# A change to a kernel

A Trainium2 kernel in raw Bass. Each change is traced through the code before it is run; then its result is given, and at the end why.

## The inputs

From the reference program:

~~~python
kernel_name = 'mk_macaron_d1_jaxref_r8_58b2b0'
~~~

The reference program's inputs, by name, type and shape:

~~~text
L0_attn_x: float32 [32, 256, 128]
L0_attn_Wq: float32 [128, 128]
L0_attn_bq: float32 [128]
L0_attn_Wk: float32 [128, 128]
L0_attn_bk: float32 [128]
L0_attn_Wv: float32 [128, 128]
L0_attn_bv: float32 [128]
L0_attn_gamma: float32 [128]
L0_attn_beta: float32 [128]
L0_ffn_k0: bool [256, 512]
L0_ffn_k1: bool [512, 512]
L0_ffn_k2: bool [512, 128]
L0_ffn_s0: float32 []
L0_ffn_s1: float32 []
L0_ffn_s2: float32 []
~~~

## The kernel

This version passes the check below. Parts that the changes do not touch are left out, as marked.

~~~python
import numpy as np
from contextlib import ExitStack
import concourse.bass as bass
from concourse import mybir
from concourse.alu_op_type import AluOpType as ALU
F32 = mybir.dt.float32
F16 = mybir.dt.float16
U8 = mybir.dt.uint8
ACT = mybir.ActivationFunctionType
AX = mybir.AxisListType
RMAX = bass.bass_isa.ReduceOp.max
P = 128
SEQ = 256
TILE = 512
TT = TILE // P
# ... lines 16 to 27 left out
HIDDEN = 512
KC = HIDDEN // P
EPS = 1e-5
XN_SCALE = 2.0 ** 8
# ... lines 32 to 35 left out
FFN_OUT = 0.5 * 2 * 2 / (XN_SCALE * W0_UNIT / 2 * W1_UNIT)
# ... lines 37 to 50 left out
Z_USES = 10
# ... lines 52 to 61 left out
AT_STATS_B_ONE = ((20, 20, 21, 21), 22)
HEAD_PIECES = 10
AT_STATS_SOLO = (27, 28)
AT_STATS_TAIL, AT_STATS_TAIL_ALONE, AT_STATS_TAIL_EARLY = (18, 30), (16, 28), (11, 22)
FIRST_IN_STEP = (0, 3)
FFN_IN = {2: 0, 3: 1, 4: 2, 5: 3}
FFN_MID = tuple((6 + n, 2 * n, 2 * n + 2) for n in range(8))
FFN_MID_DONE = {7: 0, 9: 1, 11: 2, 13: 3}
FFN_OUT_AT = {14: (0, 1), 15: (2, 3)}
# ... lines 71 to 79 stand in the diff
        self.t, self.par, self.cur, self.prev, self.prep = t, par, cur, prev, prep
        self.ffn_a, self.ffn_b = ffn_a, ffn_b
        self.pace = pace
        self.next_a, self.next_b = next_a, next_b
        self.own_contexts = own_contexts
        self.stats_a = cur and ffn_a is not None
        self.vector_b = t <= 1
        self.at = AT_OWN_LAST if own_contexts else AT_ZERO if not prev else AT_ALONE if pace else AT
        names = [n for n in self.at if (n in PREP_USES and prep) or (n in ("CT0", "CT1") and prev)]
        self.misc = {n: misc_base + i for i, n in enumerate(sorted(names, key=self.at.get))}
def macaron_layer(nc, x, wq, bq, wk, bk, wv, bv, gamma, beta, k0, k1, k2, s0, s1, s2, out):
    tokens = x.shape[0] * x.shape[1]
    TILES = tokens // TILE
    x_flat = x.rearrange("n s d -> (n s d)")
    out_flat = out.rearrange("n s d -> (n s d)")
    with ExitStack() as ctx:
        def sb(name, shape, dt=F32):
            return ctx.enter_context(nc.sbuf_tensor(name, shape, dt))
        def bank(name):
            return ctx.enter_context(nc.psum_tensor(name, [P, TILE], F32))
# ... lines 100 to 102 left out
        ident16 = sb("ident16", [P, P], F16)
        lane_order = sb("lane_order", [P, P])
        k0_raw = sb("k0_raw", [P, 2, HIDDEN], U8)
        k1_raw = sb("k1_raw", [P, KC, HIDDEN], U8)
        k2_raw = sb("k2_raw", [P, KC, P], U8)
        w0 = sb("w0", [P, HIDDEN], F16)
        w0_diff = sb("w0_diff", [P, HIDDEN], F16)
        w1 = sb("w1", [P, KC, HIDDEN], F16)
        w2 = sb("w2", [P, KC, P], F16)
# ... lines 112 to 116 left out
        ffn_scale = sb("ffn_scale", [P, 1])
# ... lines 118 to 133 left out
        wt_hi = sb("wt_hi", [P, 3, P], F16)
        wt_lo = sb("wt_lo", [P, 3, P], F16)
# ... lines 136 to 141 left out
        x0 = sb("x0", [P, TT, P])
        x1 = [sb(f"x1_{i}", [P, TT, P]) for i in range(2)]
        x2 = [sb(f"x2_{i}", [P, TT, P]) for i in range(2)]
        x3 = sb("x3", [P, TT, P])
        ffn_bn = sb("ffn_bn", [P, TT, 6])
        ffn_mv = sb("ffn_mv", [P, TT, 2])
        ffn_xc = sb("ffn_xc", [P, TT, P])
        ffn_ve = sb("ffn_ve", [P, TT])
        ffn_rs = sb("ffn_rs", [P, TT])
        ffn_xn = sb("ffn_xn", [P, TT, P])
        solo_bn = sb("solo_bn", [P, TT, 6])
        solo_mv = sb("solo_mv", [P, TT, 2])
        solo_ve = sb("solo_ve", [P, TT])
        solo_rs = sb("solo_rs", [P, TT])
        ffn_hi = sb("ffn_hi", [P, 9, TILE], F16)
        ffn_lo = sb("ffn_lo", [P, 9, TILE], F16)
        att_bn = sb("att_bn", [P, TT, 6])
        att_mv = sb("att_mv", [P, TT, 2])
        att_xc = sb("att_xc", [P, TT, P])
        att_ve = sb("att_ve", [P, TT])
        att_rs = sb("att_rs", [P, TT])
        att_xn = [sb(f"att_xn{i}", [P, TT, P]) for i in range(2)]
        att_hi = sb("att_hi", [P, TILE], F16)
        att_lo = sb("att_lo", [P, TILE], F16)
        qk_hi = [sb(f"{n}_hi", [P, TILE], F16) for n in "qk"]
        qk_lo = [sb(f"{n}_lo", [P, TILE], F16) for n in "qk"]
        q_rows = [sb(f"q_rows{i}", [P, GROUPS, TILE], F16) for i in range(2)]
        k_rows = [sb(f"k_rows{i}", [P, GROUPS, TILE], F16) for i in range(2)]
# ... lines 170 to 173 left out
        max_parts = sb("max_parts", [P, 2 * LANES, 2, 2], F16)
        max_rows = sb("max_rows", [4 * LANES, SEQ], F16)
        no_max = sb("no_max", [P, TILE], F16)
        probs = [sb(f"probs{i}", [P, LANES, TILE]) for i in range(PROBS)]
# ... lines 178 to 183 left out
        tail_xc = sb("tail_xc", [P, 2, P])
        tail_ve = sb("tail_ve", [P, 2])
        tail_rs = sb("tail_rs", [P, 2])
        tail_n = sb("tail_n", [P, 2, P])
        tail_g = sb("tail_g", [P, 2, P])
        xn_bv = [sb(f"xn_bv{i}", [P, TT, P]) for i in range(2)]
        x1_beta = [sb(f"x1_beta{i}", [P, TT, P]) for i in range(2)]
        ps_z = [bank(f"ps_z{i}") for i in range(2)]
        ps_s = ctx.enter_context(nc.psum_tensor("ps_s", [P, 2, TILE], F32))
# ... lines 193 to 198 stand in the diff
        s_k_in = [sem(f"k{i}_loaded") for i in range(3)]
        s_most = sem("w_most_steps")
        s_proj_in = sem("projections_loaded")
        s_norm_in = sem("gamma_beta_bv_loaded")
        s_tile1 = sem("tile1_loaded")
        s_x0 = sem("x0_loaded")
        s_out = sem("out_stored")
        s_const = sem("consts_made")
        s_vfill = [sem(f"v_cols{i}_filled") for i in range(2)]
# ... lines 208 to 229 left out
        s_x2 = sem("x2_done")
        s_base = sem("tail_base_done")
        q_mv, q_rs, q_xn = sem("solo_mv_done"), sem("solo_rstd_steps"), sem("solo_xn_done")
        q_full = [sem(f"solo{n}_full") for n in range(len(SOLO_BANKS))]
        q_hi = [sem(f"solo{n}_hi_made") for n in range(len(SOLO_BANKS))]
        q_lo = [sem(f"solo{n}_lo_made") for n in range(len(SOLO_BANKS))]
        s_vec = sem("vector_norm_steps")
        T = TILES
        def first_ffn(tile):
            return tile - 1 if tile <= 3 else 2 * tile - 5
        def second_ffn(tile):
            return 2 * tile + 4 if tile <= T - 5 else T + tile - 1
        def full(t, r):
            return Iteration(t, r, ffn_a=second_ffn(t - 2), ffn_b=first_ffn(t + 2),
                             next_b=first_ffn(t + 3) if t + 3 < T else None, misc_base=6 * t + 2)
# ... lines 245 to 247 left out
        LOOP_FROM, LOOP_TO = 2, TILES - 2
        tail = [Iteration(T - 2, 0, ffn_a=second_ffn(T - 4), misc_base=6 * (T - 2) + 2, pace=PACE_ALONE),
                Iteration(T - 1, 1, prep=False, ffn_a=second_ffn(T - 3), misc_base=6 * (T - 1) + 2,
                          pace=PACE_LAST, own_contexts=True)]
        L, L_PAR, L_USE = T - 1, (T - 1) % 2, 6 * (T - 1) + 4
        FFN_OF_L3 = second_ffn(T - 3)
# ... lines 254 to 305 left out
        def at_least(eng, s, n):
            if not isinstance(n, int) or n > 0:
# ... lines 308 to 310 left out
        def _(sp):
            def start_of(t):
                return t * (TILE * P) if isinstance(t, int) else sp.snap(t * (TILE * P))
            def tile_rows(flat, start):
                return flat[bass.ds(start, TILE * P)].rearrange("(b p a d) -> p b a d", b=2, p=P, a=2)
            def load_x(start):
                sp.dma_start(x0[:].rearrange("p (b a) d -> p b a d", b=2), tile_rows(x_flat, start)).then_inc(s_x0, 16)
            def store_x3(start):
                sp.dma_start(tile_rows(out_flat, start), x3[:].rearrange("p (b a) d -> p b a d", b=2)).then_inc(s_out, 16)
            def spread(par, lo, hi):
                for n in range(lo, hi):
                    if n < Q_SPREADS:
                        src = (qk_hi[0], qk_hi[0], qk_lo[0], no_max)[n]
                        sp.dma_start(q_rows[par][n::SLOTS, :, :], src[:]).then_inc(s_spread, 16)
                    else:
                        part = n - Q_SPREADS
                        sp.dma_start(k_rows[par][part::SLOTS, :, :],
                                     (qk_lo if part == 1 else qk_hi)[1][:]).then_inc(s_spread, 16)
            def place_max(t, par, hb):
                sp.wait_ge(mt_free, 4 * t + hb + 1)
                b, g0 = hb // 2, 2 * (hb % 2)
                sp.dma_start(q_rows[par][PARTS::ROWS // 2, g0:g0 + 2, b * SEQ:(b + 1) * SEQ],
                             max_rows[:]).then_inc(s_mrows, 16)
            load_x(start_of(0))
            for i, scale in enumerate((s0, s1, s2)):
                sp.dma_start(s_raw[:, i:i + 1], scale.partition_broadcast(P)).then_inc(s_ffn_in, 16)
            for i, w in enumerate((wq, wk, wv)):
                sp.dma_start(w_raw[:, i, :], w).then_inc(s_proj_in, 16)
            for i, b in enumerate((bq, bk, bv)):
                sp.dma_start(b_raw[:, i:i + 1], b.rearrange("(n a) -> n a", a=1)).then_inc(s_proj_in, 16)
            sp.dma_start(x3[:].rearrange("p (b a) d -> p b a d", b=2), tile_rows(x_flat, start_of(1))).then_inc(s_tile1, 16)
            for dst, src in ((gamma_b, gamma), (beta_b, beta), (bv_b, bv)):
                sp.dma_start(dst[:], src.partition_broadcast(P)).then_inc(s_norm_in, 16)
            sp.wait_ge(s_const, CONST_NORM)
            spread(0, PARTS, Q_SPREADS)
            sp.wait_ge(q_lo[SOLO_FIRST], Z_USES)
            load_x(start_of(2))
            sp.wait_ge(m_hi, 2)
            spread(0, 0, 2)
            sp.wait_ge(m_free, 2)
            spread(0, 2, PARTS)
            sp.wait_ge(s_kfill[1], 1)
            def steps(it):
                t, par = it.t, it.par
                if t - 1 >= 2:
                    start = start_of(t - 3)
                    sp.wait_ge(z_free, Z_USES * (second_ffn(t - 3) + 1))
                    store_x3(start)
# ... lines 359 to 362 left out
                if not it.prev:
                    place_max(t, par, 0)
                    place_max(t, par, 1)
                    sp.wait_ge(m_free, it.misc["K"] + 1)
                    spread(1 - par, 0, SPREADS)
                if it.next_b is not None:
                    start = start_of(t + 3)
                    sp.wait_ge(z_free, Z_USES * (it.ffn_b + 1))
                    load_x(start)
                if it.prep and it.prev:
                    sp.wait_ge(m_free, it.misc["K"] + 1)
                    sp.wait_ge(t_full, PAIRS * t + 1)
                    spread(1 - par, 0, SPREADS_FIRST)
                if it.cur and it.prev:
                    place_max(t, par, 1)
                if it.prep and it.prev:
                    spread(1 - par, SPREADS_FIRST, SPREADS)
                if it.cur:
                    place_max(t, par, 2)
            run(sp, steps)
            sp.wait_ge(z_free, Z_USES * (FFN_OF_L3 + 1))
            store_x3(start_of(T - 3))
# ... lines 385 to 393 stand in the diff
            g.memset(ident[:], 0.0).then_inc(s_const, 1)
            g.memset(ident16[:], 0.0).then_inc(s_const, 1)
            pool.wait_ge(s_const, 2)
            for m in (ident, ident16):
                g.affine_select(out=m[:], in_=m[:], compare_op=ALU.not_equal, fill=1.0, base=0,
                                pattern=[[-1, P]], channel_multiplier=1).then_inc(s_const, 1)
            g.memset(minus_half[:], -0.5).then_inc(s_const, 1)
            g.memset(plus_half[:], 0.5).then_inc(s_const, 1)
# ... lines 402 to 410 left out
            def normalize(dst, src, mv, xc, ve, rs, n, steps_done, k, done):
                shape = [P, n, P]
                g.tensor_tensor(ve[:], mv[:, :, 1], eps[:, 0:n], ALU.add).then_inc(steps_done, 1)
                g.tensor_tensor(xc[:], src, mv[:, :, 0:1].broadcast_to(shape), ALU.subtract)
# ... lines 415 to 417 left out
                g.tensor_tensor(dst, xc[:], rs[:].unsqueeze(2).broadcast_to(shape), ALU.mult).then_inc(done, 1)
            def inverse_deviation(rs, ve, mv, n, steps_done, k):
                g.tensor_tensor(ve[:], mv[:, :, 1], eps[:, 0:n], ALU.add).then_inc(steps_done, 1)
                pool.wait_ge(steps_done, k + 1)
                g.tensor_tensor(rs[:], ve[:], minus_half[:, 0:n], ALU.pow).then_inc(steps_done, 1)
            def solo_deviation(n):
                pool.wait_ge(q_mv, n + 1)
                inverse_deviation(solo_rs, solo_ve, solo_mv, TT, q_rs, 2 * n)
            def ffn_norm(f, src):
                at_least(pool, z_full, Z_USES * f - (Z_USES - 1))
                pool.wait_ge(f_mv, f + 1)
                normalize(ffn_xn[:], src[:], ffn_mv, ffn_xc, ffn_ve, ffn_rs, TT, f_rs, 2 * f, f_xn)
# ... lines 430 to 451 left out
            def tail_norm(t, b, par):
# ... lines 453 to 459 left out
                g.tensor_tensor(x2[par][:, 2 * b:2 * b + 2, :], tail_g[:], x1_beta[par][:, 2 * b:2 * b + 2, :],
                                ALU.add).then_inc(s_x2, 1)
            def tail_base(t, par):
                at_least(pool, s_x2, 2 * (t - 1))
# ... lines 464 to 468 left out
            solo_deviation(SOLO_FIRST)
# ... lines 470 to 474 left out
            pool.wait_ge(q_full[SOLO_FIRST], 1)
            ffn_norm(0, x3)
# ... lines 477 to 484 left out
            ffn_norm(first_ffn(2), x0)
            def steps(it):
# ... lines 487 to 499 left out
                elif it.stats_a and not alone:
                    ffn_norm(it.ffn_a, x2[par])
# ... lines 502 to 519 left out
                if it.next_b is not None and not it.vector_b:
                    ffn_norm(it.next_b, x0)
                elif it.next_b is not None and not it.prev:
                    ffn_deviation(it.next_b)
                if it.prev:
                    tail_norm(t - 1, 1, 1 - par)
                if it.own_contexts:
                    solo_deviation(SOLO_BEFORE_LAST)
            run(pool, steps)
# ... lines 529 to 537 stand in the diff
                return ps_z[use % 2]
            def ffn_transpose(f):
                if f == 0:
                    pe.wait_ge(q_lo[SOLO_FIRST], 5)
                at_least(pe, z_free, Z_USES * f - 1)
                pe.wait_ge(f_xn, f + 1)
                for i in range(TT):
                    last = pe.transpose(bank_of(0)[:, i * P:(i + 1) * P], ffn_xn[:, i, :], ident[:])
                last.then_inc(z_full, 1)
            def ffn_in(f, m):
                if f == 0 and m == 0:
                    pe.wait_ge(q_lo[SOLO_FIRST], Z_USES)
                pe.wait_ge(z_free, Z_USES * f + 1 + max(0, m - 1))
                o = bank_of(1 + m)
                pe.matmul(o[:], w0[:, m * P:(m + 1) * P], ffn_hi[:, 0, :], start=True, stop=False)
                pe.matmul(o[:], w0[:, m * P:(m + 1) * P], ffn_lo[:, 0, :], start=False, stop=True).then_inc(z_full, 1)
            def ffn_mid(f, n):
                m, k = n // KC, n % KC
                o = bank_of(5 + m)
                pe.wait_ge(z_free, Z_USES * f + max(2 + k, 4 + m))
                w = w1[:, k, m * P:(m + 1) * P]
                pe.matmul(o[:], w, ffn_hi[:, 1 + k, :], start=(k == 0), stop=False)
                last = pe.matmul(o[:], w, ffn_lo[:, 1 + k, :], start=False, stop=(k == KC - 1))
                if k == KC - 1:
                    last.then_inc(z_full, 1)
            def ffn_out(f, i, k):
                o = bank_of(9)[:, i * P:(i + 1) * P]
                if i == 0:
                    pe.wait_ge(z_free, Z_USES * f + max(6 + k, 8))
                pe.matmul(o, ffn_hi[:, 5 + k, i * P:(i + 1) * P], w2[:, k, :], start=(i == 0 and k == 0),
                          stop=False)
                last = pe.matmul(o, ffn_lo[:, 5 + k, i * P:(i + 1) * P], w2[:, k, :], start=False,
                                 stop=(i == TT - 1 and k == KC - 1))
                if i == TT - 1 and k == KC - 1:
# ... lines 572 to 576 left out
                    ffn_in(f, FFN_IN[s])
                for at, lo, hi in FFN_MID:
                    if s == at:
                        for n in range(lo, hi):
                            ffn_mid(f, n)
                for k in FFN_OUT_AT.get(s, ()):
                    for i in range(TT):
                        ffn_out(f, i, k)
            def solo_bank(n, use):
# ... lines 586 to 613 stand in the diff
            def misc_wait(use):
                at_least(pe, m_free, use)
                at_least(pe, mt_free, last_max["m"])
                uses_done[0] = use + 1
            def att_transpose(t, par, use):
                misc_wait(use)
                pe.wait_ge(a_xn, t + 1)
                for i in range(TT):
                    last = pe.transpose(ps_m[:, i * P:(i + 1) * P], att_xn[par][:, i, :], ident[:])
# ... lines 623 to 648 left out
            def scores(par, p, i, a):
                b, g, j = pair_of(p)
                r = slice(ROWS * (j + i), ROWS * (j + i + 1))
# ... lines 652 to 658 left out
            def shifted(par, p, i, a):
                b, g, _ = pair_of(p)
                j = softmax_lane(p) + i
                r = slice(ROWS * j, ROWS * (j + 1))
# ... lines 663 to 707 left out
            def max_transpose(t, hb):
# ... lines 709 to 716 left out
                for a in range(2):
                    last = pe.transpose(o[:].bitcast(F16)[0:4 * LANES, 2 * SEQ + a * P:2 * SEQ + (a + 1) * P],
# ... lines 719 to 722 left out
            def project_weights():
                pe.wait_ge(s_setd, SETD_FIT)
                pe.wait_ge(q_lo[SOLO_FIRST], 3)
                for i, order in enumerate((lane_order, lane_order, ident)):
# ... lines 727 to 735 left out
            n = SOLO_FIRST
            warm(WARM_UP)
            solo_transpose(n)
            warm(WARM_BETWEEN)
            pe.wait_ge(s_w1, 1)
            for m in range(KC):
                solo_in(n, m)
            pe.wait_ge(s_w1, 2)
            for k in range(KC):
                for m in range(KC):
                    solo_mid(n, k, m)
                if k == 0:
                    pe.wait_ge(s_setd, SETD_BOUND)
                    pe.transpose(solo_bank(n, 1)[0:3, 0:P], w_inv[:], ident[:]).then_inc(s_most, 1)
                elif k == 1:
                    pe.wait_ge(s_setd, SETD_DIAG)
                    pe.matmul(solo_bank(n, 1)[:, P:P + 3], ones[0:3, :], w_diag[0:3, :], start=True, stop=True).then_inc(s_most, 1)
# ... lines 753 to 755 left out
            for k in range(KC):
                solo_out(n, k)
            for s in range(1, HEAD_PIECES):
                what = FIRST.get(s)
                if what == "LNT":
                    pe.wait_ge(q_lo[SOLO_FIRST], 9)
# ... lines 762 to 803 left out
            def last_shifted(s):
                p = HALF // 2 + s
                if p % (HB // 2) == 0:
                    pe.wait_ge(s_mrows, 16 * (4 * L + p // (HB // 2) + 1))
                if s == 1:
                    pe.wait_ge(s_max, PAIRS * (L + 1))
                else:
                    pe.wait_ge(s_exp, PAIRS * L + (p if s == 0 else p - 1))
                b, g, _ = pair_of(p)
                for a in range(2):
                    for i in range(2):
                        r = slice(ROWS * (softmax_lane(p) + i), ROWS * (softmax_lane(p) + i + 1))
                        c = b * SEQ + a * P
                        last = pe.matmul((ps_s if s % 2 else ps_t)[:, i, a * SEQ:(a + 1) * SEQ], k_rows[L_PAR][r, g, c:c + P],
                                         q_rows[L_PAR][r, g, b * SEQ:(b + 1) * SEQ], start=True, stop=True)
                last.then_inc(t_full, 1)
            n = SOLO_BEFORE_LAST
            for s in range(HALF // 2):
                last_shifted(s)
                if s == 0:
                    context(L, L_PAR, 3)
                elif s == 1:
                    max_transpose(L, 3)
                elif s == 2:
                    context_transpose(L, 0, L_USE)
                elif s == 3:
                    context(L, L_PAR, 4)
                    pe.wait_ge(z_free, Z_USES * (FFN_OF_L3 + 1))
                    solo_transpose(n)
                elif s == 4:
                    solo_in(n, 0)
                elif s == 5:
                    context(L, L_PAR, 5)
                    solo_in(n, 1)
                elif s == 6:
                    solo_in(n, 2)
            context(L, L_PAR, 6)
            solo_in(n, 3)
            context(L, L_PAR, 7)
# ... lines 843 to 867 stand in the diff
            def z_split(f, use):
                act.wait_ge(z_full, Z_USES * f + use + 1)
                a_.activation(ffn_hi[:, use, :], ps_z[use % 2][:], ACT.Relu if use else ACT.Copy,
                              scale=1.0 if use else XN_SCALE).then_inc(z_hi, 1)
            def ffn_piece(f, s):
                if s == 0:
                    z_split(f, 0)
                elif s in FFN_IN:
                    z_split(f, 1 + FFN_IN[s])
                elif s in FFN_MID_DONE:
# ... lines 878 to 884 stand in the diff
                a_.activation(att_hi[:], ps_m[:], ACT.Copy, scale=XN_SCALE).then_inc(m_hi, 1)
            def qk_split(w, use, o=ps_m):
                act.wait_ge(m_full, use + 1)
                a_.activation(qk_hi[w][:], o[:], ACT.Identity, bias=b_fit[:, w:w + 1]).then_inc(m_hi, 1)
            def v_copy(t, par, use):
                act.wait_ge(m_full, use + 1)
                at_least(act, c_full, 2 * GROUPS * (t - 1))
                a_.activation(v_cols[par][:].rearrange("p t h c -> p (t h) c")[:, :, 0:HD],
                              ps_m[:].rearrange("p (n i) -> p n i", i=HD), ACT.Copy,
                              scale=v_unscale[:, 0:1]).then_inc(m_free, 1)
            def exps(t, p, o=ps_t):
# ... lines 896 to 901 left out
                a_.activation(probs[n % PROBS][:, j:j + 2, :], o[:], ACT.Exp,
                              scale=score_scale[:, 0:1]).then_inc(s_exp, 1)
            def copy_max(t, hb):
# ... lines 905 to 907 left out
                a_.activation(max_rows[:], o[:].bitcast(F16)[0:4 * LANES, 2 * SEQ:3 * SEQ], ACT.Copy).then_inc(mt_free, 1)
            def context_copy(t, grp):
                if grp % 2:
                    act.wait_ge(c_full, 2 * GROUPS * t + grp + 1)
                    a_.activation(ctx_t[:, grp // 2, :], ps_c[:, 0:SEQ], ACT.Copy).then_inc(c_free, 1)
            for dst, src, i in zip((k0_raw, k1_raw, k2_raw), (k0, k1, k2), s_k_in):
                a_.dma_start(dst[:], src.rearrange("(c p) n -> p c n", p=P)).then_inc(i, 16)
            act.wait_ge(s_setd, SETD_W0)
            a_.activation(w0[:], w0_diff[:], ACT.Copy, scale=w0_scale[:, 0:1]).then_inc(s_w1, 1)
            n = SOLO_FIRST
            solo_split(n, 0)
            act.wait_ge(s_k_in[1], 16)
            act.wait_ge(s_setd, SETD_W1)
            a_.activation(w1[:], k1_raw[:], ACT.Identity, bias=w1_scale[:, 1:2], scale=w1_scale[:, 0:1]).then_inc(s_w1, 1)
            act.wait_ge(q_hi[n], 2)
            for use in range(2, 9):
                solo_split(n, use)
            act.wait_ge(s_wt, 1)
            a_.activation(wt_hi[:].rearrange("p i n -> p (i n)"), ps_s[:, 0, 0:3 * P], ACT.Copy).then_inc(s_wthi, 1)
            ffn_piece(0, 0)
            for s in range(1, HEAD_PIECES):
# ... lines 929 to 934 left out
                elif what == "K":
# ... lines 936 to 938 left out
                    for part in (0, 2):
                        a_.dma_start(k_rows[0][part::SLOTS, :, :], qk_hi[1][:]).then_inc(s_spread, 16)
                    act.wait_ge(m_free, 3)
                    a_.dma_start(k_rows[0][1::SLOTS, :, :], qk_lo[1][:]).then_inc(s_spread, 16)
# ... lines 943 to 978 left out
            for s in range(HALF // 2):
                exps(L, HALF // 2 + s, ps_s if s % 2 else ps_t)
                if s == 0:
                    context_copy(L, 3)
                elif s == 1:
                    copy_max(L, 3)
                elif s == 6:
                    context_copy(L, 5)
            n = SOLO_BEFORE_LAST
            act.wait_ge(q_hi[n], 3)
# ... lines 989 to 999 stand in the diff
            done = [0]
            def step(ins):
                done[0] += 1
                ins.then_inc(s_setd, 1)
            def so_far():
                dve.wait_ge(s_setd, done[0])
            def setup_signs():
                dve.wait_ge(s_k_in[0], 16)
# ... lines 1008 to 1027 left out
            def setup_scales():
                dve.wait_ge(s_k_in[2], 16)
                step(v.tensor_scalar(score_tmp[:], s_tmp[:, 2:3], s_tmp[:, 3:4], FFN_OUT, ALU.mult, ALU.mult))
                step(v.tensor_scalar(w2[:], k2_raw[:], 2.0, -1.0, ALU.mult, ALU.add))
                so_far()
                step(v.tensor_tensor(ffn_scale[:], score_tmp[:], s_raw[:, 2:3], ALU.mult))
# ... lines 1034 to 1041 left out
            def setup_most():
                dve.wait_ge(s_most, 1)
                step(v.tensor_reduce(w_top[0:3, :], solo_banks["z1"][0:3, 0:P], AX.X, ALU.max))
# ... lines 1045 to 1047 left out
            def setup_fit():
                dve.wait_ge(s_most, 2)
                step(v.tensor_scalar(w_norm[:], solo_banks["z1"][:, P:P + 3], 1e-30, None, ALU.max))
# ... lines 1051 to 1055 left out
                for i in range(3):
                    last = v.tensor_scalar(w_fit[:, i, :], w_raw[:, i, :], w_factor[:, i:i + 1], 1.0 / XN_SCALE,
# ... lines 1058 to 1071 left out
            def stats(src, bn, n, bn_done):
                for i in range(n):
                    last = v.bn_stats(bn[:, i, :], src[:, i, :])
                last.then_inc(bn_done, 1)
            def mean_var(bn, mv, n, mv_done):
                for i in range(n):
                    last = v.bn_aggr(mv[:, i, :], bn[:, i, :])
                last.then_inc(mv_done, 1)
            def ffn_stats(src):
                stats(src, ffn_bn, TT, f_bn)
# ... lines 1082 to 1086 left out
            def z_rest(f, use):
                dve.wait_ge(z_hi, 9 * f + use + 1)
                if use:
                    v.scalar_tensor_tensor(out=ffn_lo[:, use, :], in0=ps_z[use % 2][:], scalar=0.0,
                                           in1=ffn_hi[:, use, :], op0=ALU.max, op1=ALU.subtract).then_inc(z_free, 1)
                else:
                    v.scalar_tensor_tensor(out=ffn_lo[:, 0, :], in0=ps_z[0][:], scalar=XN_SCALE,
                                           in1=ffn_hi[:, 0, :], op0=ALU.mult, op1=ALU.subtract).then_inc(z_free, 1)
            def ffn_residual(f, src, dst, stored=None, based=None):
                dve.wait_ge(z_full, Z_USES * f + Z_USES)
                if based is not None:
                    dve.wait_ge(s_base, based)
                if stored is not None:
                    at_least(dve, s_out, 16 * stored)
                v.scalar_tensor_tensor(out=dst[:].rearrange("p t d -> p (t d)"), in0=ps_z[1][:],
                                       scalar=ffn_scale[:, 0:1], in1=src[:].rearrange("p t d -> p (t d)"),
                                       op0=ALU.mult, op1=ALU.add).then_inc(z_free, 1)
            def ffn_piece(f, s, src, dst, stored=None, based=None):
# ... lines 1105 to 1108 left out
                elif s in FFN_MID_DONE:
                    z_rest(f, 5 + FFN_MID_DONE[s])
                elif s == FFN_RESIDUAL:
                    ffn_residual(f, src, dst, stored, based)
            vec_done = [0]
            def vec_step(ins):
                vec_done[0] += 1
                ins.then_inc(s_vec, 1)
# ... lines 1117 to 1137 stand in the diff
                scale_rows(ffn_xn, src, ffn_mv, ffn_rs, TT).then_inc(f_xn, 1)
            def att_apply(t, par):
                dve.wait_ge(a_rs, 2 * t + 2)
# ... lines 1141 to 1160 stand in the diff
                    if when[i] == s:
                        last = v.bn_stats(bn[:, i, :], src[:, i, :])
                if s == when[-1]:
                    last.then_inc(bn_done, 1)
            def att_stats(par, f):
                dve.wait_ge(z_free, Z_USES * (f + 1))
                stats(x1[par], att_bn, TT, a_bn)
            def att_mean_var_wait(t):
                at_least(dve, a_xn, t)
                dve.wait_ge(a_bn, t + 1)
            def att_rest(t):
                dve.wait_ge(m_hi, 3 * t + 1)
                v.scalar_tensor_tensor(out=att_lo[:], in0=ps_m[:], scalar=XN_SCALE, in1=att_hi[:],
# ... lines 1174 to 1189 left out
                dve.wait_ge(m_full, use + 1)
                v.reciprocal(den[:], contexts_by_head()[:, :, :, HD]).then_inc(s_den, 1)
            def context_norm(t, b):
                dve.wait_ge(s_den, 2 * t + b + 1)
                at_least(dve, s_y, 2 * t + b)
                v.tensor_tensor(ctx_n[:].rearrange("p a (h i) -> p a h i", i=HD), contexts_by_head()[:, :, :, 0:HD],
                                den[:].unsqueeze(3).broadcast_to([P, 2, HEADS, HD]), ALU.mult).then_inc(m_free, 1)
            def tail_stats(t, b):
                dve.wait_ge(s_y, 2 * t + b + 1)
# ... lines 1199 to 1205 stand in the diff
            setup_squares()
            solo_rest(n, 0)
            solo_split(n, 1)
            solo_rest(n, 1)
            setup_bound()
            for use in range(2, 5):
                solo_rest(n, use)
            setup_most()
            setup_scales()
            dve.wait_ge(s_tile1, 16)
            ffn_stats(x3)
# ... lines 1217 to 1219 left out
            for use in range(5, 9):
                solo_rest(n, use)
            ffn_piece(0, 0, x3, x1[1])
            solo_residual(n, x0, x1[0])
            dve.wait_ge(q_lo[n], Z_USES)
# ... lines 1225 to 1229 left out
            for s in range(1, HEAD_PIECES):
# ... lines 1231 to 1237 left out
                ffn_piece(0, s, x3, x1[1])
                if s == 6:
                    dve.wait_ge(s_x0, 16 * 2)
                    ffn_stats(x0)
                    ffn_mean_var_wait(first_ffn(2))
                    ffn_mean_var(first_ffn(2))
            def steps(it):
                t, par = it.t, it.par
                for s in range(UNITS):
# ... lines 1247 to 1261 left out
                    if s == 0 and t - 1 >= 2:
                        ffn_residual(second_ffn(t - 3), x2[1 - par], x3, stored=t - 3)
# ... lines 1264 to 1267 left out
                    for f, second, piece in pieces:
                        if second:
                            ffn_piece(f, piece, x2[par], x3, stored=t - 2)
                        elif f == 0:
                            ffn_piece(f, piece, x3, x1[1])
                        else:
                            ffn_piece(f, piece, x0, x1[par], based=t + 1)
# ... lines 1275 to 1282 left out
                    if it.own_contexts and s == AT_STATS_SOLO[1]:
                        dve.wait_ge(z_full, Z_USES * it.ffn_a + 1)
                        solo_norm(SOLO_BEFORE_LAST, x2[1 - par])
# ... lines 1286 to 1303 left out
                    if it.pace and it.stats_a and s == AT_NORM_A_ALONE[it.own_contexts]:
                        ffn_apply(it.ffn_a, x2[par])
                    if it.vector_b and s == stats_b[1] + AFTER_STATS_B[t]:
                        ffn_apply(it.next_b, x0)
# ... lines 1308 to 1312 left out
                    if not it.prev and s in AT_STATS_NEXT_ZERO[0]:
                        dve.wait_ge(z_free, Z_USES)
                        some_stats(x1[1], att_bn, AT_STATS_NEXT_ZERO[0], s, a_bn)
                    if next_prep and s in stats_prep[0]:
                        dve.wait_ge(z_free, Z_USES * (it.ffn_b + 1))
                        some_stats(x1[par], att_bn, stats_prep[0], s, a_bn)
                    if it.next_b is not None and s in stats_b[0]:
                        dve.wait_ge(s_x0, 16 * (t + 3))
                        some_stats(x0, ffn_bn, stats_b[0], s, f_bn)
                    if it.stats_a and s in stats_a[0]:
                        dve.wait_ge(s_x2, 2 * (t - 1))
# ... lines 1324 to 1330 stand in the diff
            context_den(L, 0, L_USE)
            context_norm(L, 0)
            solo_split(n, 0)
            solo_rest(n, 0)
            solo_split(n, 1)
            solo_rest(n, 1)
            tail_stats(L, 0)
            dve.wait_ge(t_bn, 2 * L + 1)
            mean_var(tail_bn, tail_mv, 2, t_mv)
# ... lines 1340 to 1353 stand in the diff
            vec_step(v.tensor_tensor(tail_g[:], tail_n[:], gamma_b[:].unsqueeze(1).broadcast_to([P, 2, P]), ALU.mult))
# ... lines 1355 to 1374 stand in the diff
    import concourse.bacc as bacc
    from concourse.bass_utils import run_bass_kernel_spmd
    nc = bacc.Bacc("TRN2", target_bir_lowering=False, num_devices=1)
    arrays, args = {}, []
    for name in NAMES:
        a = np.ascontiguousarray(inputs[name])
        if a.ndim == 0:
            a = a.reshape(1)
        arrays[name] = a
# ... lines 1384 to 1389 left out
~~~

## The check

Each version is built for the chip and then run in the instruction-level simulator with its race detector on. The run must end, and the outputs must be finite and agree with the reference within bounds. A version can fail by a data race, a semaphore race, a deadlock, NaN or inf, wrong values, a read of memory that it has not written, or a refusal by the build. The simulator fills memory that was never written with NaN and refuses most reads of bytes that still belong to an earlier tile.

## Change 1, to the kernel above

~~~diff
--- before.py
+++ after.py
@@ -71,9 +71,11 @@
 FFN_RESIDUAL = 15
 SOLO_BANKS = (("z0", "z1", "s0", "s1", "z0", "t0", "t1", "c", "m", "z1"),
               ("z0", "z1", "z0", "z1", "z0", "s0", "s1", "t0", "t1", "z1"),
+              ("z0", "c", "m", "z0", "c", "s0", "s1", "t0", "t1", "z1"),
               ("z0", "c", "m", "z0", "c", "s0", "s1", "t0", "t1", "z1"),)
-SOLO_IN_WAITS = ((1, 1, 1, 1), (1, 1, 2, 3), (1, 1, 1, 2),)
-SOLO_FIRST, SOLO_BEFORE_LAST, SOLO_LAST = 0, 1, 2
+SOLO_IN_WAITS = ((1, 1, 1, 1), (1, 1, 2, 3), (1, 1, 1, 2), (1, 1, 1, 2),)
+SOLO_ROWS = (range(0, TT), range(0, TT), range(0, TT // 2), range(TT // 2, TT))
+SOLO_FIRST, SOLO_BEFORE_LAST, SOLO_LAST_A, SOLO_LAST_B = 0, 1, 2, 3
 class Iteration:
     def __init__(self, t, par, cur=True, prev=True, prep=True, ffn_a=None, ffn_b=None,
                  next_a=None, next_b=None, misc_base=None, pace=None, own_contexts=False):
@@ -193,6 +195,8 @@
         ps_t = ctx.enter_context(nc.psum_tensor("ps_t", [P, 2, TILE], F32))
         ps_c = bank("ps_c")
         ps_m = bank("ps_m")
+        def solo_columns(n):
+            return slice(P * SOLO_ROWS[n].start, P * SOLO_ROWS[n].stop)
         solo_banks = {"z0": ps_z[0][:], "z1": ps_z[1][:], "s0": ps_s[:, 0, :], "s1": ps_s[:, 1, :],
                       "t0": ps_t[:, 0, :], "t1": ps_t[:, 1, :], "c": ps_c[:], "m": ps_m[:]}
         s_ffn_in = sem("ffn_scales_loaded")
@@ -385,9 +389,10 @@
             place_max(L, L_PAR, 3)
             sp.wait_ge(q_lo[SOLO_BEFORE_LAST], Z_USES)
             store_x3(start_of(T - 2))
-            sp.wait_ge(q_lo[SOLO_LAST], Z_USES)
-            store_x3(start_of(T - 1))
-            sp.wait_ge(s_out, 16 * TILES)
+            for b, n in enumerate((SOLO_LAST_A, SOLO_LAST_B)):
+                sp.wait_ge(q_lo[n], Z_USES)
+                sp.dma_start(tile_rows(out_flat, start_of(T - 1))[:, b], x0[:, 2 * b:2 * b + 2, :]).then_inc(s_out, 16)
+            sp.wait_ge(s_out, 16 * (TILES + 1))
         @block.gpsimd
         def _(pool):
             g = nc.gpsimd
@@ -529,9 +534,10 @@
             split_max(L, 3)
             tail_y(L, 0, L_PAR, L_USE)
             tail_norm(L, 0, L_PAR)
+            solo_deviation(SOLO_LAST_A)
             pool.wait_ge(t_mv, 2 * L + 2)
             inverse_deviation(tail_rs, tail_ve, tail_mv, 2, t_rs, 4 * L + 2)
-            solo_deviation(SOLO_LAST)
+            solo_deviation(SOLO_LAST_B)
         @block.tensor
         def _(pe):
             def bank_of(use):
@@ -586,28 +592,32 @@
                 return solo_banks[SOLO_BANKS[n][use]]
             def solo_transpose(n):
                 pe.wait_ge(q_xn, n + 1)
-                for i in range(TT):
+                for i in SOLO_ROWS[n]:
                     last = pe.transpose(solo_bank(n, 0)[:, i * P:(i + 1) * P], ffn_xn[:, i, :], ident[:])
                 last.then_inc(q_full[n], 1)
             def solo_in(n, m):
                 pe.wait_ge(q_lo[n], SOLO_IN_WAITS[n][m])
-                w, o = w0[:, m * P:(m + 1) * P], solo_bank(n, 1 + m)
-                pe.matmul(o, w, ffn_hi[:, 0, :], start=True, stop=False)
-                pe.matmul(o, w, ffn_lo[:, 0, :], start=False, stop=True).then_inc(q_full[n], 1)
+                w, c = w0[:, m * P:(m + 1) * P], solo_columns(n)
+                o = solo_bank(n, 1 + m)[:, c]
+                pe.matmul(o, w, ffn_hi[:, 0, c], start=True, stop=False)
+                pe.matmul(o, w, ffn_lo[:, 0, c], start=False, stop=True).then_inc(q_full[n], 1)
             def solo_mid(n, k, m):
                 pe.wait_ge(q_lo[n], 2 + k)
-                w, o = w1[:, k, m * P:(m + 1) * P], solo_bank(n, 5 + m)
-                pe.matmul(o, w, ffn_hi[:, 1 + k, :], start=(k == 0), stop=False)
-                last = pe.matmul(o, w, ffn_lo[:, 1 + k, :], start=False, stop=(k == KC - 1))
+                w, c = w1[:, k, m * P:(m + 1) * P], solo_columns(n)
+                o = solo_bank(n, 5 + m)[:, c]
+                pe.matmul(o, w, ffn_hi[:, 1 + k, c], start=(k == 0), stop=False)
+                last = pe.matmul(o, w, ffn_lo[:, 1 + k, c], start=False, stop=(k == KC - 1))
                 if k == KC - 1:
                     last.then_inc(q_full[n], 1)
             def solo_out(n, k):
                 pe.wait_ge(q_lo[n], 6 + k)
-                for i in range(TT):
+                rows = SOLO_ROWS[n]
+                for i in rows:
                     o = solo_bank(n, 9)[:, i * P:(i + 1) * P]
-                    pe.matmul(o, ffn_hi[:, 5 + k, i * P:(i + 1) * P], w2[:, k, :], start=(i == 0 and k == 0), stop=False)
+                    pe.matmul(o, ffn_hi[:, 5 + k, i * P:(i + 1) * P], w2[:, k, :], start=(i == rows[0] and k == 0),
+                              stop=False)
                     last = pe.matmul(o, ffn_lo[:, 5 + k, i * P:(i + 1) * P], w2[:, k, :], start=False,
-                                     stop=(i == TT - 1 and k == KC - 1))
+                                     stop=(i == rows[-1] and k == KC - 1))
                 if k == KC - 1:
                     last.then_inc(q_full[n], 1)
             pairs_done, uses_done, last_max = [0], [0], {"c": 0, "m": 0}
@@ -843,25 +853,49 @@
             for m in range(KC):
                 solo_mid(n, 0, m)
             context_transpose(L, 1, L_USE + 1)
-            for k in range(1, KC):
-                for m in range(KC):
-                    solo_mid(n, k, m)
-            n = SOLO_LAST
-            solo_transpose(n)
-            solo_out(n - 1, 0)
-            solo_out(n - 1, 1)
-            solo_in(n, 0)
+            for m in range(KC):
+                solo_mid(n, 1, m)
+            a, b = SOLO_LAST_A, SOLO_LAST_B
+            solo_transpose(a)
+            for m in range(KC):
+                solo_mid(n, 2, m)
+            solo_in(a, 0)
             pe.wait_ge(m_free, L_USE + 2)
-            solo_in(n, 1)
-            solo_out(n - 1, 2)
-            solo_out(n - 1, 3)
-            solo_in(n, 2)
-            solo_in(n, 3)
+            solo_in(a, 1)
+            solo_in(a, 2)
+            for m in range(KC):
+                solo_mid(n, 3, m)
+            solo_in(a, 3)
+            solo_out(n, 0)
             for k in range(KC):
-                for m in range(KC):
-                    solo_mid(n, k, m)
+                solo_mid(a, k, 0)
+            solo_out(n, 1)
             for k in range(KC):
-                solo_out(n, k)
+                solo_mid(a, k, 1)
+            solo_transpose(b)
+            solo_out(n, 2)
+            for k in range(KC):
+                solo_mid(a, k, 2)
+            solo_in(b, 0)
+            solo_in(b, 1)
+            solo_out(n, 3)
+            for k in range(KC):
+                solo_mid(a, k, 3)
+            solo_in(b, 2)
+            solo_in(b, 3)
+            pe.wait_ge(q_lo[n], Z_USES)
+            solo_out(a, 0)
+            solo_out(a, 1)
+            for m in range(2):
+                for k in range(KC):
+                    solo_mid(b, k, m)
+            solo_out(a, 2)
+            solo_out(a, 3)
+            for m in range(2, KC):
+                for k in range(KC):
+                    solo_mid(b, k, m)
+            for k in range(KC):
+                solo_out(b, k)
         @block.scalar
         def _(act):
             a_ = nc.scalar
@@ -878,7 +912,8 @@
                     z_split(f, 5 + FFN_MID_DONE[s])
             def solo_split(n, use):
                 act.wait_ge(q_full[n], use + 1)
-                a_.activation(ffn_hi[:, use, :], solo_banks[SOLO_BANKS[n][use]], ACT.Relu if use else ACT.Copy,
+                c = solo_columns(n)
+                a_.activation(ffn_hi[:, use, c], solo_banks[SOLO_BANKS[n][use]][:, c], ACT.Relu if use else ACT.Copy,
                               scale=1.0 if use else XN_SCALE).then_inc(q_hi[n], 1)
             def att_split(use):
                 act.wait_ge(m_full, use + 1)
@@ -989,11 +1024,25 @@
             solo_split(n, 3)
             solo_split(n, 4)
             context_copy(L, 7)
-            for use in range(5, 9):
+            a, b = SOLO_LAST_A, SOLO_LAST_B
+            solo_split(a, 0)
+            for use in range(5, 7):
                 solo_split(n, use)
-            n = SOLO_LAST
-            for use in range(9):
-                solo_split(n, use)
+            solo_split(a, 1)
+            solo_split(a, 2)
+            solo_split(n, 7)
+            solo_split(a, 3)
+            solo_split(n, 8)
+            solo_split(a, 4)
+            solo_split(a, 5)
+            solo_split(b, 0)
+            solo_split(a, 6)
+            solo_split(b, 1)
+            solo_split(a, 7)
+            solo_split(b, 2)
+            solo_split(a, 8)
+            for use in range(3, 9):
+                solo_split(b, use)
         @block.vector
         def _(dve):
             v = nc.vector
@@ -1117,21 +1166,21 @@
             def vec_so_far():
                 dve.wait_ge(s_vec, vec_done[0])
             def scale_rows(dst, src, mv, rs, n):
-                for i in range(n):
+                for i in range(n) if isinstance(n, int) else n:
                     last = v.tensor_scalar(dst[:, i, :], src[:, i, :], mv[:, i, 0:1], rs[:, i:i + 1],
                                            ALU.subtract, ALU.mult)
                 return last
-            def solo_stats(src, bn, mv):
-                for i in range(TT):
+            def solo_stats(n, src, bn, mv):
+                for i in SOLO_ROWS[n]:
                     last = v.bn_stats(bn[:, i, :], src[:, i, :])
                 vec_step(last)
                 vec_so_far()
-                for i in range(TT):
+                for i in SOLO_ROWS[n]:
                     last = v.bn_aggr(mv[:, i, :], bn[:, i, :])
                 last.then_inc(q_mv, 1)
             def solo_norm(n, src):
                 dve.wait_ge(q_rs, 2 * n + 2)
-                scale_rows(ffn_xn, src, solo_mv, solo_rs, TT).then_inc(q_xn, 1)
+                scale_rows(ffn_xn, src, solo_mv, solo_rs, SOLO_ROWS[n]).then_inc(q_xn, 1)
             def ffn_apply(f, src):
                 dve.wait_ge(f_rs, 2 * f + 2)
                 at_least(dve, z_full, Z_USES * f - (Z_USES - 1))
@@ -1141,20 +1190,24 @@
                 scale_rows(att_xn[par], x1[par], att_mv, att_rs, TT).then_inc(a_xn, 1)
             def solo_split(n, use):
                 dve.wait_ge(q_full[n], use + 1)
-                o = solo_banks[SOLO_BANKS[n][use]]
-                v.tensor_scalar(ffn_hi[:, use, :], o, 0.0 if use else XN_SCALE, None,
+                c = solo_columns(n)
+                o = solo_banks[SOLO_BANKS[n][use]][:, c]
+                v.tensor_scalar(ffn_hi[:, use, c], o, 0.0 if use else XN_SCALE, None,
                                 ALU.max if use else ALU.mult).then_inc(q_hi[n], 1)
             def solo_rest(n, use):
                 dve.wait_ge(q_hi[n], use + 1)
-                v.scalar_tensor_tensor(out=ffn_lo[:, use, :], in0=solo_banks[SOLO_BANKS[n][use]],
-                                       scalar=0.0 if use else XN_SCALE, in1=ffn_hi[:, use, :],
+                c = solo_columns(n)
+                v.scalar_tensor_tensor(out=ffn_lo[:, use, c], in0=solo_banks[SOLO_BANKS[n][use]][:, c],
+                                       scalar=0.0 if use else XN_SCALE, in1=ffn_hi[:, use, c],
                                        op0=ALU.max if use else ALU.mult, op1=ALU.subtract).then_inc(q_lo[n], 1)
             def solo_residual(n, src, dst, stored=None):
                 dve.wait_ge(q_full[n], Z_USES)
                 if stored is not None:
                     dve.wait_ge(s_out, 16 * stored)
-                v.scalar_tensor_tensor(out=dst[:].rearrange("p t d -> p (t d)"), in0=solo_banks[SOLO_BANKS[n][9]],
-                                       scalar=ffn_scale[:, 0:1], in1=src[:].rearrange("p t d -> p (t d)"),
+                c = solo_columns(n)
+                v.scalar_tensor_tensor(out=dst[:].rearrange("p t d -> p (t d)")[:, c],
+                                       in0=solo_banks[SOLO_BANKS[n][9]][:, c],
+                                       scalar=ffn_scale[:, 0:1], in1=src[:].rearrange("p t d -> p (t d)")[:, c],
                                        op0=ALU.mult, op1=ALU.add).then_inc(q_lo[n], 1)
             def some_stats(src, bn, when, s, bn_done):
                 for i in range(TT):
@@ -1199,7 +1252,7 @@
                 stats(att_y, tail_bn, 2, t_bn)
             n = SOLO_FIRST
             dve.wait_ge(s_x0, 16)
-            solo_stats(x0, solo_bn, solo_mv)
+            solo_stats(n, x0, solo_bn, solo_mv)
             setup_signs()
             solo_norm(n, x0)
             setup_w1()
@@ -1324,7 +1377,7 @@
                         some_stats(x2[par], ffn_bn, stats_a[0], s, f_bn)
                     if it.own_contexts and s == AT_STATS_SOLO[0]:
                         dve.wait_ge(s_x2, 2 * t)
-                        solo_stats(x2[1 - par], solo_bn, solo_mv)
+                        solo_stats(SOLO_BEFORE_LAST, x2[1 - par], solo_bn, solo_mv)
             run(dve, steps)
             n = SOLO_BEFORE_LAST
             ffn_residual(FFN_OF_L3, x2[1 - T % 2], x3, stored=T - 3)
@@ -1340,14 +1393,19 @@
             solo_split(n, 2)
             for use in range(2, 5):
                 solo_rest(n, use)
+            a, b = SOLO_LAST_A, SOLO_LAST_B
+            dve.wait_ge(s_x2, 2 * L + 1)
+            solo_stats(a, x2[L_PAR], solo_bn, solo_mv)
             context_den(L, 1, L_USE + 1)
             context_norm(L, 1)
             dve.wait_ge(m_free, L_USE + 2)
-            dve.wait_ge(s_x2, 2 * L + 1)
             v.tensor_tensor(att_y[:], ctx_n[:], xn_bv[L_PAR][:, 2:4, :], ALU.add).then_inc(s_y, 1)
             tail_stats(L, 1)
             dve.wait_ge(t_bn, 2 * L + 2)
             mean_var(tail_bn, tail_mv, 2, t_mv)
+            dve.wait_ge(q_full[n], 1)
+            solo_norm(a, x2[L_PAR])
+            solo_rest(a, 0)
             dve.wait_ge(t_rs, 4 * L + 4)
             vec_step(scale_rows(tail_n, att_y, tail_mv, tail_rs, 2))
             vec_so_far()
@@ -1355,20 +1413,33 @@
             vec_so_far()
             v.tensor_tensor(x2[L_PAR][:, 2:4, :], tail_g[:], x1_beta[L_PAR][:, 2:4, :], ALU.add).then_inc(s_x2, 1)
             dve.wait_ge(s_x2, 2 * T)
-            solo_stats(x2[L_PAR], solo_bn, solo_mv)
-            dve.wait_ge(q_full[n], 1)
-            solo_norm(SOLO_LAST, x2[L_PAR])
+            solo_stats(b, x2[L_PAR], solo_bn, solo_mv)
             solo_rest(n, 5)
+            solo_rest(a, 1)
             solo_rest(n, 6)
-            solo_rest(n + 1, 0)
+            dve.wait_ge(q_full[a], 1)
+            solo_norm(b, x2[L_PAR])
+            solo_rest(a, 2)
             solo_rest(n, 7)
+            solo_rest(a, 3)
             solo_rest(n, 8)
-            solo_rest(n + 1, 1)
+            solo_rest(a, 4)
+            solo_rest(b, 0)
+            solo_rest(a, 5)
+            solo_rest(a, 6)
+            solo_rest(b, 1)
+            solo_rest(b, 2)
             solo_residual(n, x2[T % 2], x3, stored=T - 2)
-            n = SOLO_LAST
-            for use in range(2, 9):
-                solo_rest(n, use)
-            solo_residual(n, x2[L_PAR], x3, stored=T - 1)
+            solo_rest(a, 7)
+            solo_rest(b, 3)
+            solo_rest(a, 8)
+            solo_rest(b, 4)
+            solo_rest(b, 5)
+            solo_rest(b, 6)
+            solo_residual(a, x2[L_PAR], x0)
+            solo_rest(b, 7)
+            solo_rest(b, 8)
+            solo_residual(b, x2[L_PAR], x0)
 NAMES = ["L0_attn_x", "L0_attn_Wq", "L0_attn_bq", "L0_attn_Wk", "L0_attn_bk", "L0_attn_Wv", "L0_attn_bv",
          "L0_attn_gamma", "L0_attn_beta", "L0_ffn_k0", "L0_ffn_k1", "L0_ffn_k2", "L0_ffn_s0", "L0_ffn_s1", "L0_ffn_s2"]
 def kernel(**inputs):
~~~

### Trace

1. The diff, hunk by hunk.
 - Constants: a fourth `SOLO_BANKS` row, `SOLO_ROWS`, and LAST split into A (n=2, rows 0-1) and B (n=3, rows 2-3).
 - `solo_columns`: A is 0:256, B is 256:512, others 0:512.
 - Sync: two half stores of tile T-1 from `x0`; final wait is `16 * (TILES + 1)`.
 - GpSimd: two deviations, A before the `t_mv` wait.
 - PE helpers: column slices; `start` at `rows[0]`.
 - PE tail: n, a and b interleaved over z0, z1, s0, s1, t0, t1, c, m.
 - ACT: sliced `solo_split`, new order.
 - DVE helpers: row and column slices. DVE tail: new order, residuals a and b into `x0`.

2. Stores. Full stores are tiles 0..T-2, so T-1 of them, plus two halves: T+1 DMAs, matching `16 * (TILES + 1)`. `q_lo[a]` gets nine rests and a residual, 10 = `Z_USES`; the same for b. `tile_rows(...)[:, b]` is [P, 2, P], as is `x0[:, 2*b:2*b+2, :]`. The n residual waits `s_out` 16*(T-2), tiles 0..T-3; store T-2 is issued only after `q_lo[n]` reaches 10, so that count is unmixed. `x0` was last used by the last first-FFN residual on DVE, long past; the two halves are disjoint. Closed.

3. Statistics. Does `solo_deviation(A)` read unwritten bytes? It covers all TT rows, and rows 2-3 of `solo_mv` hold n=1 values: written and unused. Could `solo_stats(b)` overwrite `solo_mv` while GpSimd reads? `solo_norm(a)` comes first and waits `q_rs` 2*2+2 = 6. Could deviation B overwrite `solo_rs` under norm(a)? It waits `q_mv` 4, incremented after norm(a) on DVE. The moved `s_x2` wait (2L+1) still precedes the `att_y` write, and it makes rows 0-1 of `x2[L_PAR]` ready for A. Closed.

4. Early deadlock check. DVE: stats(a), context_norm(L,1), norm(a), rest(a,0). Norm(a) needs GpSimd deviation A, which needs only `q_mv` 3. Rest(a,0) needs ACT `solo_split(a, 0)`, hence PE `solo_transpose(a)`, placed after mid(n,1) (`q_lo[n]` >= 3, already reached by rest(n,4)). GpSimd then takes `t_mv` 2L+2, signalled before norm(a). No cycle.

5. PE middle trips. Transpose(a) writes z0; its last reader, rest(n,4), precedes norm(a), whose `q_xn` 3 gates it. In(a,0) uses c after context_transpose(L,1), which consumes the last context copy through a helper whose lines are left out; the old code had the same helper before this bank's reuse. In(a,1) uses m after `m_free` L_USE+2. In(a,2) reuses z0 after rest(a,0). In(a,3) reuses c at `q_lo[a]` >= 2, after rest(a,1). DVE has rest(n,5) ahead of rest(a,1), needing mid(n,3,0), which PE issues before in(a,3). No cycle.

6. Mids of a. Mid(a,k,0) waits `q_lo[a]` up to 5, so rest(a,4). DVE reaches it through n6, norm(b), a2, n7, a3, n8; every mid(n,3,*) and in(a,*) is already issued. s0 is free because out(n,0) waited `q_lo[n]` >= 6; s1, t0, t1 likewise at 7, 8, 9. `ffn_hi[:, 5, 0:256]` is rewritten by split(a,5) only after mid(a,3,0), behind out(n,0) in PE order; 6, 7 and 8 follow alike. For `ffn_hi[:, 4]`, split(a,4) follows in(a,3), behind mid(n,3). The matching lo writes follow the splits through `q_hi`. Closed.

7. Starts of b. Transpose(b) writes z0 columns 256:512 after `q_lo[a]` >= 5, so rest(a,3) has left the bank. In(b,0) uses c after rest(a,4); in(b,1) uses m after rest(a,2); in(b,2) uses z0 after rest(b,0); in(b,3) uses c at `q_lo[b]` >= 2. DVE order b0, a5, a6, b1, b2 against ACT order a5, b0, a6, b1, a7, b2 finds each producer earlier on PE. `pe.wait_ge(q_lo[n], Z_USES)` then holds out(a,0) until residual n has left z1. Closed.

8. Mids of b. Mid(b,*,0) and mid(b,*,1) touch s0 and s1 after out(a,0) and out(a,1) waited `q_lo[a]` 6 and 7, so a's readers have left. T0 and t1 follow out(a,2) and out(a,3) at 8 and 9. The `start=True` clears bits over the whole bank, but a's groups there are closed and read. Closed.

9. Bank z1 at the end. PE `solo_out(b, 0)` waits only `q_lo[b]` >= 6, meaning rest(b,5), and `solo_out(b, 1)` waits 7, rest(b,6). DVE runs `solo_rest(b, 5)`, `solo_rest(b, 6)`, then `solo_residual(a, x2[L_PAR], x0)`, which reads z1 columns 0:256. Does anything put that read before PE writes z1 columns 256:512? `q_lo[b]` >= 8 does, but first at out(b,2). `q_lo[a]` >= 10 is waited only by Sync. The preceding mid(b,*,3) waits at most `q_lo[b]` 5. So k=0 and k=1 of out(b) are unordered against the DVE read of the same bank, same partitions. The columns are disjoint, but the Trainium skill's PSUM page says that a different address in the same bank and quadrant still collides, so PSUM must be guarded by bank and quadrant.

10. How likely is it to be met? Between rest(b,4) and out(b,0), PE has about 26 matmuls of 256 columns and eight short ones, near 3 us. DVE probably finishes residual(a) about 2.3 us after that point, so on a nominal schedule the two may not overlap in time. A check based on ordering at bank level reports them; one by bytes or by real overlap does not. The kernel keeps `last_max["c"]`, although the printed contexts use ps_c columns 0:256 and maxima start at fp32 column 256; that is consistent with bank-level ordering being kept elsewhere.

11. Remaining: residual(b) waits `q_full[b]` 10, after out(b,3); rest(b,7) and rest(b,8) follow mids already issued. No deadlock and no wrong bytes appear: residual(a) reads data that the clearing of bits does not change.

12. Weighing: values, counts and progress hold. The one fault is the missing order on z1 between `solo_residual(a, ...)` and `solo_out(b, 0)` and `solo_out(b, 1)`. It is possible rather than certain on the clock, but nothing orders it. The forecast is a PSUM bank conflict reported as a data race, with a pass as the close alternative.

Verdict before the run: it fails with a data race (chance of passing: 42 in 100).

### Result

The version failed with a data race.

~~~text
PsumBankConflict: PSUM bank conflict (core 0): DVE READ(ps_z1) and the earlier PE WRITE(ps_z1) both use PSUM bank 1, partitions 0-31, and nothing orders them: the earlier instruction is PE instruction #6258 and engine DVE is only synchronized with PE instructions through #6238.
Prior Instruction I-10028 :  PE Matmult out=[dt.float32@ps_z1_set+384:[[512, 128], [1, 128]]] in=[dt.float16@w2_set:[[512, 128], [1, 128]], dt.float16@ffn_lo_set+2944:[[4608, 128], [1, 128]]] start_tensor_calc=False stop_tensor_calc=False tile_size=(128, 128) tile_position=(0, 0) 
Current Instruction I-14132 : DVE TensorScalarPtr wait:S[solo2_full]>=10 out=[dt.float32@x0_set:[[512, 128], [1, 256]]] in=[dt.float32@ps_z1_set:[[512, 128], [1, 256]], dt.float32@ffn_scale_set:[[1, 128], [1, 1]], dt.float32@x2_1_set:[[512, 128], [1, 256]]] op0=AluOpType.mult reverse0=False op1=AluOpType.add reverse1=False apply_transpose=False is_tensor_scalar_addr=False is_scalar_tensor_tensor=True is_tensor_tensor_scan=False negate_second_output=False  update:S[solo2_lo_made]++1
~~~

## Trying a fix

Step 9 found it. PE #6258 is `solo_out(b, 0)`: column 384 is i = 3, and `ffn_lo_set+2944` is 5 * 512 + 384, so k = 0. The DVE read waiting `S[solo2_full]>=10` is `solo_residual(a, ...)`; PE must wait for its completion before writing z1 again.

~~~diff
--- before.py
+++ after.py
@@ -895,4 +895,5 @@
                 for k in range(KC):
                     solo_mid(b, k, m)
+            pe.wait_ge(q_lo[a], Z_USES)
             for k in range(KC):
                 solo_out(b, k)
~~~

The tenth increment of `q_lo[a]` comes from `solo_residual(a, ...)`, so all of `solo_out(b, ...)` now follows the read of z1. DVE first needs only `solo_out(a, 3)` and b's mids 0 and 1, all issued earlier on PE, so no cycle arises. The other reuses of z0, c, m and the score banks already follow their readers. The remaining risk is a second conflict hidden by this stop or resting on left-out helpers. Chance of passing: 88 in 100.

The patched version passed the check.

The pass bears out that the missing order on z1 was the only fault that the check finds; the patched version was not run on a chip. The new wait is needed only for k = 0 and 1 of `solo_out(b, k)`, whose missing order after that read was the fault: k = 2 and 3 already followed it through `q_lo[b]` >= 8. Moving the residual ahead of `solo_rest(b, 5)` would also order them, but was not run. The forecast's clearance of bank c rests partly on the left-out `context_transpose`.

## Why change 1 failed

The deciding rule, in the message and on the Trainium skill's PSUM page, is order per bank and 32-partition quadrant; disjoint columns do not lift it. Before the change one group of `solo_out` wrote z1 for the last tile and its residual came last, with no later writer. Two halves sharing z1 made one. A chip is exposed too: the page reports an error and mostly wrong data for colliding reads. Whether the two overlap in time was not run.

The trace in hindsight. The forecast was right, and step 9 decided it. The message settles step 10's doubt: the checker judges order by bank and partitions, not by bytes. Step 11 claims too much in "no wrong bytes appear": the PSUM page says that colliding reads mostly return wrong data, so this holds only without overlap in time. Step 10's "about 2.3 us" is a guess, not run; its 26 long and eight short matmuls recount correctly. Step 2's last use of `x0` rested partly on left-out lines. The patched version's pass fits the progress arguments of steps 4 to 8.

To carry over. When a tile is split into column halves that run interleaved, list for each PSUM bank and 32-partition quadrant the accesses of different engines, above all the last reader of one half and the first writer of the other, and find the chain of waits and program order that orders them; disjoint columns of one bank need it as well.
